# A change to a kernel

A Trainium2 kernel in Tile. Each change is traced through the code before it is run; then its result is given, and at the end why.

## The inputs

From the reference program:

~~~python
kernel_name = 'mk_seq_postln_d1_jaxref_r4_4b3da6'
~~~

The reference program's inputs, by name, type and shape:

~~~text
L0_attn_x: float32 [8, 512, 256]
L0_attn_Wq: float32 [256, 256]
L0_attn_bq: float32 [256]
L0_attn_Wk: float32 [256, 256]
L0_attn_bk: float32 [256]
L0_attn_Wv: float32 [256, 256]
L0_attn_bv: float32 [256]
L0_attn_Wg: float32 [256, 256]
L0_attn_bg: float32 [256]
L0_attn_Wo: float32 [256, 256]
L0_attn_bo: float32 [256]
L0_ffn_gate_w: float32 [16, 256]
L0_ffn_w1: float32 [16, 256, 128]
L0_ffn_w2: float32 [16, 128, 256]
L0_ffn_w3: float32 [16, 256, 128]
L0_ffn_ws1: float32 [256, 256]
L0_ffn_ws2: float32 [256, 256]
L0_ffn_ws3: float32 [256, 256]
~~~

## The kernel

This version passes the check below.

~~~python
import contextlib
from contextlib import ExitStack
import concourse.bass as bass
import concourse.tile as tile
from concourse import mybir
from concourse.masks import make_identity
from concourse._compat import with_exitstack
FP = mybir.dt.float32
FR = mybir.dt.float32r
BF = mybir.dt.bfloat16
I32 = mybir.dt.int32
U32 = mybir.dt.uint32
AF = mybir.ActivationFunctionType
ALU = mybir.AluOpType
AX = mybir.AxisListType
ET = mybir.EngineType
P = 128
EPS = 1e-5
TOPK = 4
NGROUPS = 4
TOPK_GROUPS = 2
HDIM = 16
ROW = 268
PARTS = ((0, 1, 2, 3), (4, 5, 6, 7))
BANKS = dict(pa=2, pt=2, ph=2, pat=1, py=1)
RCHUNK = 8
class Stream:
    def __init__(self, steps):
        self.steps, self.done = steps, False
    def pull(self, time):
        got = 0.0
        while got < time and not self.done:
            try:
                got += next(self.steps)
            except StopIteration:
                self.done = True
        return got
def weave(main, *others):
    owed = [0.0] * len(others)
    while not main.done:
        took = main.pull(1.0)
        for i, (stream, share) in enumerate(others):
            owed[i] += took * share
            if owed[i] > 0:
                owed[i] -= stream.pull(owed[i])
@with_exitstack
def kernel_body(
    ctx: ExitStack,
    tc: tile.TileContext,
    x: bass.AP,
    Wq: bass.AP,
    bq: bass.AP,
    Wk: bass.AP,
    bk: bass.AP,
    Wv: bass.AP,
    bv: bass.AP,
    Wg: bass.AP,
    bg: bass.AP,
    Wo: bass.AP,
    bo: bass.AP,
    gate_w: bass.AP,
    w1: bass.AP,
    w2: bass.AP,
    w3: bass.AP,
    ws1: bass.AP,
    ws2: bass.AP,
    ws3: bass.AP,
    xT: bass.AP,
    out: bass.AP,
):
    nc = tc.nc
    B, S, D = x.shape
    E, _, I = w1.shape
    SI = ws1.shape[1]
    NT = S // P
    KC = D // P
    SC = SI // P
    GS = E // NGROUPS
    assert S == 512 and D == 256 and I == P and SI == 256
    const = ctx.enter_context(tc.tile_pool(name="const", bufs=1))
    wk = ctx.enter_context(tc.tile_pool(name="wk", bufs=1))
    small = ctx.enter_context(tc.tile_pool(name="small", bufs=2))
    moe = ctx.enter_context(tc.tile_pool(name="moe", bufs=2))
    dram = ctx.enter_context(tc.tile_pool(name="dram", bufs=1, space=bass.MemoryType.DRAM))
    psum = ctx.enter_context(tc.tile_pool(name="psum", bufs=1, space=bass.MemoryType.PSUM))
    def ct(name, shape, dt=FP, tag=None):
        return const.tile(shape, dt, tag=tag or name, name=name)
    ident = ct("ident", [P, P])
    make_identity(nc, ident)
    ones_f = ct("ones_f", [P, P])
    nc.gpsimd.memset(ones_f, 1.0)
    low_f = wk.tile([P, P], FP, tag="rq", name="low_f")
    nc.gpsimd.affine_select(
        out=low_f, in_=ones_f, compare_op=ALU.is_gt, fill=0.0, base=0,
        pattern=[[1, P]], channel_multiplier=-1,
    )
    low = ct("low", [P, P], BF)
    nc.vector.tensor_copy(low, low_f)
    ones = ct("ones", [P, P], BF)
    nc.vector.tensor_copy(ones, ones_f)
    mhalf = ct("mhalf", [P, NT])
    nc.gpsimd.memset(mhalf, -0.5)
    blockdiag = ct("blockdiag", [P, P // HDIM, HDIM])
    nc.gpsimd.memset(blockdiag, 0.5)
    nc.gpsimd.affine_select(
        out=blockdiag, in_=blockdiag, compare_op=ALU.is_ge, fill=0.0, base=0,
        pattern=[[-HDIM, P // HDIM], [0, HDIM]], channel_multiplier=1,
    )
    nc.gpsimd.affine_select(
        out=blockdiag, in_=blockdiag, compare_op=ALU.is_ge, fill=0.0, base=HDIM - 1,
        pattern=[[HDIM, P // HDIM], [0, HDIM]], channel_multiplier=-1,
    )
    before = ct("before", [P, NGROUPS, NGROUPS])
    nc.gpsimd.affine_select(
        out=before, in_=ones_f[:, 0 : NGROUPS * NGROUPS].rearrange("p (i j) -> p i j", j=NGROUPS),
        compare_op=ALU.is_gt, fill=0.0, base=0,
        pattern=[[1, NGROUPS], [-1, NGROUPS]], channel_multiplier=0,
    )
    upto = ct("upto", [P, E, E], BF)
    nc.gpsimd.memset(upto, 1.0)
    nc.gpsimd.affine_select(
        out=upto, in_=upto, compare_op=ALU.is_ge, fill=0.0, base=0,
        pattern=[[1, E], [-1, E]], channel_multiplier=0,
    )
    def counted(name, pattern, base, mult, n):
        i = wk.tile([P, n], I32, tag="rq", name=name + "_i")
        nc.gpsimd.iota(i, pattern=pattern, base=base, channel_multiplier=mult)
        f = ct(name, [P, n])
        nc.vector.tensor_copy(f, i)
        return f
    index = counted("index", [[1, E]], 0, 0, E)
    limit_g = ct("limit_g", [P, NGROUPS])
    nc.vector.tensor_scalar(
        limit_g, index[:, 0:NGROUPS], float(TOPK_GROUPS - (NGROUPS - 1)), None, ALU.add
    )
    lane = counted("lane", [[0, 1]], 0, 1, 1)
    second = ct("second", [P, 1])
    nc.vector.tensor_scalar(second, lane, 1.0, None, ALU.min)
    sign = ct("sign", [P, 1])
    nc.vector.tensor_scalar(sign, second, -2.0, 1.0, ALU.mult, ALU.add)
    def split(dst_hi, dst_lo, raw, lo_engine):
        nc.scalar.copy(dst_hi, raw)
        lo_engine.tensor_tensor(dst_lo, raw, dst_hi.bitcast(FP), ALU.subtract)
    def halves(name, parts, width, engine, stage, tag=None):
        raw = wk.tile([P, KC, width], FP, tag=stage, name=f"{name}_raw", bufs=1)
        at = 0
        for src in parts:
            n = src.shape[1]
            nc.sync.dma_start(
                out=raw[:, :, at : at + n], in_=src.rearrange("(c p) n -> p c n", p=P)
            )
            at += n
        hi = ct(name + "_h", [P, KC, width], FR, tag=tag and tag + "_h")
        lo = ct(name + "_l", [P, KC, width], FR, tag=tag and tag + "_l")
        split(hi, lo, raw, engine)
        return hi, lo
    xraws = {}
    xbs = {}
    def load_x(b: int):
        xraws[b] = wk.tile([P, KC, S], FP, tag="xraw", name=f"xraw_{b}")
        nc.sync.dma_start(out=xraws[b], in_=xT[b].rearrange("(c p) s -> p c s", p=P))
    def load_xb(b: int):
        xbs[b] = wk.tile([P, NT, D], FP, tag="xb", name=f"xb_{b}")
        nc.sync.dma_start(out=xbs[b], in_=x[b].rearrange("(t p) d -> p t d", p=P))
    xsplit = {}
    def split_x(b: int, raw):
        xh = wk.tile([P, KC, S], FR, tag="xh", name=f"xh_{b}")
        xl = wk.tile([P, KC, S], FR, tag="xl", name=f"xl_{b}")
        split(xh, xl, raw, nc.vector)
        xsplit[b] = (xh, xl)
    ones2 = wk.tile([2, P], FP, tag="ek", name="ones2")
    nc.gpsimd.memset(ones2, 1.0)
    pair = ct("pair", [2, P], FR)
    nc.vector.tensor_copy(pair, ones2)
    bias = ct("bias", [2, 2 * D], FR)
    bv_diag = ct("bv_diag", [P, KC, P])
    def load_bias():
        raw = wk.tile([2, 2 * D], FP, tag="rq", name="bias_raw")
        nc.sync.dma_start(out=raw[:, 0:D], in_=bk.partition_broadcast(2))
        nc.sync.dma_start(out=raw[:, D:], in_=bo.partition_broadcast(2))
        nc.scalar.copy(bias, raw)
        whole = wk.tile([2, 2 * D], FP, tag="q", name="bias_rest")
        nc.vector.tensor_scalar(whole, raw, second[0:2, :], None, ALU.mult)
        nc.vector.scalar_tensor_tensor(
            bias, bias.bitcast(FP), sign[0:2, :], whole, ALU.mult, ALU.add
        )
        nc.sync.dma_start(
            out=bv_diag.rearrange("p m n -> p (m n)"), in_=bv.partition_broadcast(P)
        )
        nc.vector.tensor_tensor(
            bv_diag, bv_diag,
            blockdiag.rearrange("p h d -> p (h d)").unsqueeze(1).to_broadcast([P, KC, P]),
            ALU.mult,
        )
    load_x(0)
    split_x(0, xraws.pop(0))
    wkv = halves("wkv", (Wk, Wv), 2 * D, nc.vector, "g", tag="wa")
    load_bias()
    wg_ = halves("wg", (Wg,), D, nc.gpsimd, "gl")
    bg_sb = ct("bg_sb", [P, KC])
    nc.sync.dma_start(out=bg_sb, in_=bg.rearrange("(c p) -> p c", p=P))
    nc.vector.tensor_scalar(bg_sb, bg_sb, 0.5, None, ALU.mult)
    wq_ = halves("wq", (Wq,), D, nc.gpsimd, "q")
    bq_sb = ct("bq_sb", [P, KC])
    nc.sync.dma_start(out=bq_sb, in_=bq.rearrange("(c p) -> p c", p=P))
    load_xb(0)
    wo_ = halves("wo", (Wo,), D, nc.gpsimd, "gh")
    load_x(1)
    w13h = ct("w13h", [P, E, KC, 2 * I], FR)
    w13l = ct("w13l", [P, E, KC, 2 * I], FR)
    w2h = ct("w2h", [P, E, D], FR)
    w2l = ct("w2l", [P, E, D], FR)
    def load_experts():
        raws = {}
        for e in range(E + 1):
            if e < E:
                raw = moe.tile([P, KC, 2 * I], FP, tag="by", name=f"w13_raw{e}")
                for n, src in enumerate((w1, w3)):
                    nc.sync.dma_start(
                        out=raw[:, :, n * I : (n + 1) * I],
                        in_=src[e].rearrange("(c p) i -> p c i", p=P),
                    )
                raw2 = moe.tile([P, D], FP, tag="bx", name=f"w2_raw{e}", bufs=3)
                nc.sync.dma_start(out=raw2, in_=w2[e])
                raws[e] = (raw, raw2)
            if e > 0:
                raw, raw2 = raws.pop(e - 1)
                split(w13h[:, e - 1], w13l[:, e - 1], raw, nc.vector)
                split(w2h[:, e - 1], w2l[:, e - 1], raw2, nc.gpsimd)
            yield 1
    gwT = ct("gwT", [P, KC, E])
    def load_gate():
        gw_sb = wk.tile([E, D], FP, tag="rq", name="gw_sb")
        nc.sync.dma_start(out=gw_sb, in_=gate_w)
        pgw = pa("pgw")
        for c in range(KC):
            nc.tensor.transpose(
                pgw[:, c * E : (c + 1) * E], gw_sb[:, c * P : (c + 1) * P], ident[0:E, 0:E]
            )
        nc.vector.tensor_copy(gwT.rearrange("p c e -> p (c e)"), pgw[:, 0 : KC * E])
    x1_d = dram.tile([B, P, NT, D], FP, tag="x1_d", name="x1_d")
    x1T_d = dram.tile([B, P, KC, S], FP, tag="x1T_d", name="x1T_d")
    parts = []
    for n, seqs in enumerate(PARTS):
        ntok = len(seqs) * S
        seg = ntok + P
        tiles = (ntok * TOPK + E * (P - 1)) // P
        tiles += tiles % 2
        parts.append(dict(
            n=n, seqs=seqs, ntok=ntok, seg=seg, tiles=tiles, none=ntok * TOPK + tiles * P,
            xs=dram.tile([E * seg + P, ROW], FP, tag=f"xs{n}", name=f"xs{n}"),
            ys=dram.tile([ntok * TOPK + tiles * P, D], FP, tag=f"ys{n}", name=f"ys{n}"),
            scattered=False, returned=False, silu=n > 0, scale=1.0 if n > 0 else 0.5,
        ))
    part_of = {b: p for p in parts for b in p["seqs"]}
    for p in parts:
        p["start"] = counted(f"start{p['n']}", [[p["seg"], E]], 0, 0, E)
        p["goal"] = counted(
            f"goal{p['n']}", [[P * TOPK, NT], [1, TOPK]], -p["none"], TOPK, NT * TOPK,
        )
        p["spare"] = counted(
            f"spare{p['n']}", [[P, p["tiles"]]], p["ntok"] * TOPK, 1, p["tiles"]
        )
        p["run"] = p["start"]
    empty = ct("empty", [P, ROW])
    nc.gpsimd.memset(empty, 0.0)
    nc.gpsimd.memset(empty[:, D : D + TOPK], -1.0)
    def apart(ins, part, key):
        ins = getattr(ins, "ins", ins)
        group = f"{key}{part['n']}"
        if part.get(key):
            tc.declare_no_dep(ins, group=group, reason="the rows differ")
        part[key] = True
        tc.add_to_no_dep_group(group, ins)
    def mm3(out_ap, terms, start=True):
        n = len(terms)
        for i, ((lh, ll), (rh, rl)) in enumerate(terms):
            for k, (l, r) in enumerate(((lh, rh), (lh, rl), (ll, rh))):
                nc.tensor.matmul(
                    out_ap, l, r,
                    start=(start and i == 0 and k == 0), stop=(i == n - 1 and k == 2),
                )
    def normal_scale(src, name):
        stats = small.tile([P, NT, 6], FP, tag="stats", name=f"stats{name}")
        mv = small.tile([P, NT, 2], FP, tag="mv", name=f"mv{name}")
        for t in range(NT):
            nc.vector.bn_stats(stats[:, t, :], src[:, t, :])
        for t in range(NT):
            nc.vector.bn_aggr(mv[:, t, :], stats[:, t, :])
        rstd = small.tile([P, NT], FP, tag="rstd", name=f"rstd{name}")
        nc.vector.tensor_scalar(rstd, mv[:, :, 1], EPS, None, ALU.add)
        ins = nc.gpsimd.tensor_tensor(rstd, rstd, mhalf, ALU.pow)
        return mv, rstd, ins
    def normalize(dst, src, mv, rstd):
        for t in range(NT):
            nc.vector.tensor_scalar(
                dst[:, t, 0:D], src[:, t, :], mv[:, t, 0:1], rstd[:, t : t + 1],
                ALU.subtract, ALU.mult,
            )
    def pa(name, shape=(P, 512), tag="pa"):
        return psum.tile(list(shape), FP, tag=tag, name=name, bufs=BANKS[tag])
    state = {}
    def keys_values(b: int, t: int):
        st = state[b]
        if t == 0:
            st["k"] = wk.tile([P, NT, D], FP, tag="k", name=f"k_{b}")
            st["v"] = wk.tile([P, NT, KC, P + 1], FP, tag="v", name=f"v_{b}")
            nc.gpsimd.memset(st["v"][:, :, :, P], 1.0)
        xh, xl = xsplit[b]
        pk = pa(f"pk_{b}_{t}")
        cols = slice(t * P, (t + 1) * P)
        mm3(pk, [
            ((xh[:, c, cols], xl[:, c, cols]), (wkv[0][:, c, :], wkv[1][:, c, :]))
            for c in range(KC)
        ])
        nc.tensor.matmul(
            pk[:, 0:D], pair, bias[:, 0:D], start=False, stop=True, skip_group_check=True
        )
        k = st["k"][:, t, :]
        ek = wk.tile([P, D], FP, tag="ek", name=f"ek_{b}_{t}")
        nc.scalar.activation(ek, pk[:, 0:D], AF.Exp)
        nc.scalar.activation(k, pk[:, 0:D], AF.Relu)
        nc.scalar.copy(
            st["v"][:, t, :, 0:P], pk[:, D:].rearrange("p (m n) -> p m n", n=P)
        )
        nc.vector.scalar_tensor_tensor(k, ek, 1.0, k, ALU.min, ALU.add)
    def by_feature(b: int, m: int, w, name):
        xh, xl = xsplit[b]
        ph = pa(f"{name}_{b}_{m}")
        cols = slice(m * P, (m + 1) * P)
        mm3(ph, [
            ((w[0][:, c, cols], w[1][:, c, cols]), (xh[:, c, :], xl[:, c, :]))
            for c in range(KC)
        ])
        return ph
    def gate(b: int, m: int):
        st = state[b]
        if m == 0:
            st["g"] = wk.tile([P, KC, S], FP, tag="g", name=f"g_{b}")
        pg = by_feature(b, m, wg_, "pg")
        nc.scalar.activation(
            st["g"][:, m, :], pg, AF.Tanh, bias=bg_sb[:, m : m + 1], scale=0.5
        )
    def queries(b: int, m: int):
        st = state[b]
        if m == 0:
            st["q"] = wk.tile([P, KC, S], FP, tag="q", name=f"q_{b}")
        pq = by_feature(b, m, wq_, "pq")
        q = st["q"][:, m, :]
        rq = wk.tile([P, S], FP, tag="rq", name=f"rq_{b}_{m}")
        nc.scalar.activation(q, pq, AF.Exp, bias=bq_sb[:, m : m + 1])
        nc.scalar.activation(rq, pq, AF.Relu, bias=bq_sb[:, m : m + 1])
        nc.vector.scalar_tensor_tensor(q, q, 1.0, rq, ALU.min, ALU.add)
    def keys_by_values(b: int):
        st = state[b]
        ks, vs = st.pop("k"), st.pop("v")
        pkv = pa(f"pkv_{b}", (P, KC, P + 1))
        for m in range(KC):
            for t in range(NT):
                nc.tensor.matmul(
                    pkv[:, m, :], ks[:, t, m * P : (m + 1) * P], vs[:, t, m, :],
                    start=(t == 0), stop=(t == NT - 1),
                )
        total = small.tile([P, KC], FP, tag="ksum", name=f"ksum_{b}")
        nc.vector.tensor_copy(total, pkv[:, :, P])
        st["kv"] = wk.tile([P, KC, P], FP, tag="ek", name=f"kvbd_{b}")
        nc.vector.tensor_tensor(
            st["kv"], pkv[:, :, 0:P],
            blockdiag.rearrange("p h d -> p (h d)").unsqueeze(1).to_broadcast([P, KC, P]),
            ALU.mult,
        )
        for m in range(KC):
            nc.vector.scalar_tensor_tensor(
                st["kv"][:, m, :], bv_diag[:, m, :], total[:, m : m + 1], st["kv"][:, m, :],
                ALU.mult, ALU.add,
            )
    def attend(b: int, m: int):
        st = state[b]
        if m == 0:
            st["gh"] = wk.tile([P, KC, S], FR, tag="gh", name=f"gh_{b}")
            st["gl"] = wk.tile([P, KC, S], FR, tag="gl", name=f"gl_{b}")
        pat = pa(f"pat_{b}_{m}")
        nc.tensor.matmul(pat, st["kv"][:, m, :], st["q"][:, m, :], start=True, stop=True)
        g = st["g"][:, m, :]
        nc.vector.scalar_tensor_tensor(g, g, 1.0, pat, ALU.add, ALU.mult)
        split(st["gh"][:, m, :], st["gl"][:, m, :], g, nc.vector)
    def project(b: int, t0: int):
        st, xb = state[b], xbs[b]
        gh, gl = st["gh"], st["gl"]
        po = pa(f"po_{b}_{t0}", (P, 2, D))
        for j in range(2):
            cols = slice((t0 + j) * P, (t0 + j + 1) * P)
            nc.tensor.matmul(po[:, j, :], pair, bias[:, D:], start=True, stop=False)
            mm3(po[:, j, :], [
                ((gh[:, m, cols], gl[:, m, cols]), (wo_[0][:, m, :], wo_[1][:, m, :]))
                for m in range(KC)
            ], start=False)
        nc.vector.tensor_tensor(xb[:, t0 : t0 + 2, :], po, xb[:, t0 : t0 + 2, :], ALU.add)
    def scales(b: int):
        state[b]["scales"] = normal_scale(xbs[b], f"1_{b}")
    def standard(b: int):
        st, part, xb = state[b], part_of[b], xbs[b]
        xe = wk.tile([P, NT, ROW], FP, tag="xe", name=f"xe_{b}", bufs=2)
        nc.vector.tensor_scalar(
            xe[:, :, D + TOPK : D + 2 * TOPK], part["goal"].rearrange("p (t k) -> p t k", k=TOPK),
            float(part["seqs"].index(b) * S * TOPK), None, ALU.add,
        )
        normalize(xe, xb, *st["scales"][:2])
        st["xe"] = xe
        if b + 1 < B:
            load_xb(b + 1)
    def turn_x1(b: int):
        st, xe = state[b], state[b]["xe"]
        tag = "pt" if b in parts[0]["seqs"] else "pa"
        x1T = wk.tile([P, KC, S], FP, tag="gl", name=f"x1T_{b}")
        for c in range(KC):
            pt = pa(f"pt_{b}_{c}", tag=tag)
            for t in range(NT):
                nc.tensor.transpose(
                    pt[:, t * P : (t + 1) * P], xe[:, t, c * P : (c + 1) * P], ident
                )
            nc.scalar.copy(x1T[:, c, :], pt)
        nc.scalar.dma_start(out=x1T_d[b], in_=x1T)
        st["x1T"] = x1T
    def score(b: int):
        st = state[b]
        x1T = st.pop("x1T")
        nc.sync.dma_start(out=x1_d[b], in_=st["xe"][:, :, 0:D])
        pl = pa(f"pl_{b}", (P, NT, E), "pat" if b in parts[0]["seqs"] else "pa")
        for t in range(NT):
            for c in range(KC):
                nc.tensor.matmul(
                    pl[:, t, :], x1T[:, c, t * P : (t + 1) * P], gwT[:, c, :],
                    start=(c == 0), stop=(c == KC - 1),
                )
        top = small.tile([P, NT], FP, tag="top", name=f"top_{b}")
        nc.vector.tensor_reduce(top, pl, AX.X, ALU.max)
        prob = small.tile([P, NT, E], FP, tag="prob", name=f"prob_{b}")
        nc.vector.tensor_tensor(
            prob, pl, top.unsqueeze(2).to_broadcast([P, NT, E]), ALU.subtract
        )
        nc.scalar.activation(prob, prob, AF.Exp)
        st["prob"] = prob
    def groups(b: int):
        st = state[b]
        prob = st["prob"]
        total = small.tile([P, NT], FP, tag="total", name=f"total_{b}")
        nc.vector.tensor_reduce(total, prob, AX.X, ALU.add)
        nc.vector.reciprocal(total, total)
        nc.vector.tensor_tensor(
            prob, prob, total.unsqueeze(2).to_broadcast([P, NT, E]), ALU.mult
        )
        G = NGROUPS
        best = small.tile([P, NT, G], FP, tag="best", name=f"best_{b}")
        nc.vector.tensor_reduce(
            best, prob.rearrange("p t (g s) -> p t g s", s=GS), AX.X, ALU.max
        )
        ge = small.tile([P, NT, G, G], FP, tag="ge", name=f"ge_{b}", bufs=1)
        nc.vector.tensor_tensor(
            ge, best.unsqueeze(2).to_broadcast([P, NT, G, G]),
            best.unsqueeze(3).to_broadcast([P, NT, G, G]), ALU.is_ge,
        )
        nc.vector.tensor_tensor(
            ge, ge, before.unsqueeze(1).to_broadcast([P, NT, G, G]), ALU.mult
        )
        ahead = small.tile([P, NT, G], FP, tag="ahead", name=f"ahead_{b}")
        behind = small.tile([P, NT, G], FP, tag="behind", name=f"behind_{b}")
        nc.vector.tensor_reduce(ahead, ge, AX.X, ALU.add)
        nc.vector.tensor_reduce(behind, ge.rearrange("p t i j -> p t j i"), AX.X, ALU.add)
        nc.vector.tensor_tensor(ahead, ahead, behind, ALU.subtract)
        nc.vector.tensor_tensor(
            ahead, ahead, limit_g.unsqueeze(1).to_broadcast([P, NT, G]), ALU.is_lt
        )
        masked = small.tile([P, NT, E], FP, tag="masked", name=f"masked_{b}")
        nc.vector.tensor_tensor(
            masked.rearrange("p t (g s) -> p t g s", s=GS),
            prob.rearrange("p t (g s) -> p t g s", s=GS),
            ahead.unsqueeze(3).to_broadcast([P, NT, G, GS]), ALU.mult,
        )
        st["masked"] = masked
    def choose(b: int):
        st = state[b]
        masked, xe = st.pop("masked"), st["xe"]
        high = small.tile([P, NT, 8], FP, tag="high", name=f"high_{b}")
        found = small.tile([P, NT, 8], U32, tag="found", name=f"found_{b}")
        for t in range(NT):
            nc.vector.max(high[:, t, :], masked[:, t, :])
        for t in range(NT):
            nc.vector.max_index(found[:, t, :], high[:, t, :], masked[:, t, :])
        nc.vector.tensor_copy(xe[:, :, D : D + TOPK], found[:, :, 0:TOPK])
        pick = small.tile([P, NT, TOPK, E], FP, tag="pick", name=f"pick_{b}", bufs=1)
        nc.vector.tensor_tensor(
            pick, index.unsqueeze(1).unsqueeze(1).to_broadcast([P, NT, TOPK, E]),
            xe[:, :, D : D + TOPK].unsqueeze(3).to_broadcast([P, NT, TOPK, E]), ALU.is_equal,
        )
        sel = small.tile([P, NT, E], BF, tag="sel", name=f"sel_{b}")
        nc.vector.tensor_reduce(sel, pick.rearrange("p t k e -> p t e k"), AX.X, ALU.max)
        st["pick"], st["sel"] = pick, sel
    def rank(b: int):
        st, part = state[b], part_of[b]
        sel, pick, xe, prob = st.pop("sel"), st.pop("pick"), st["xe"], st.pop("prob")
        pr = pa(f"pr_{b}", (P, NT + 1, E), "py" if b in parts[0]["seqs"] else "pa")
        nc.tensor.matmul(
            pr[:, 0:NT, :], low, sel, start=True, stop=False, skip_group_check=True
        )
        for t in range(NT):
            nc.tensor.matmul(
                pr[:, t + 1 :, :], ones, sel[:, t : t + 1, :].to_broadcast([P, NT - t, E]),
                start=False, stop=(t == NT - 1), skip_group_check=True,
            )
        each = small.tile([P, NT, TOPK, E], FP, tag="each", name=f"each_{b}", bufs=1)
        nc.vector.tensor_tensor(
            each, pick, prob.unsqueeze(2).to_broadcast([P, NT, TOPK, E]), ALU.mult
        )
        place = small.tile([P, NT, E], FP, tag="rankd", name=f"place_{b}")
        nc.vector.tensor_tensor(
            place, pr[:, 0:NT, :], part["run"].unsqueeze(1).to_broadcast([P, NT, E]), ALU.add
        )
        half = small.tile([P, NT, TOPK], FP, tag="half", name=f"half_{b}")
        nc.vector.tensor_reduce(half, each, AX.X, ALU.add)
        run = small.tile([P, E], FP, tag="run", name=f"run_{b}")
        nc.vector.tensor_tensor(run, pr[:, NT, :], part["run"], ALU.add)
        part["run"] = run
        nc.vector.tensor_scalar(
            xe[:, :, D + 2 * TOPK : ROW], half, part["scale"], None, ALU.mult
        )
        nc.vector.tensor_tensor(
            each, pick, place.unsqueeze(2).to_broadcast([P, NT, TOPK, E]), ALU.mult
        )
        slot_f = small.tile([P, NT, TOPK], FP, tag="slot_f", name=f"slot_f_{b}")
        nc.vector.tensor_reduce(slot_f, each, AX.X, ALU.add)
        slot = small.tile([P, NT, TOPK], I32, tag="slot", name=f"slot_{b}")
        nc.vector.tensor_copy(slot, slot_f)
        st["slot"] = slot
    def behind(ins):
        return tc.issue_after(getattr(ins, "ins", ins)) if ins else contextlib.nullcontext()
    def dispatch(b: int, t: int):
        st, part = state[b], part_of[b]
        for k in range(TOPK):
            with behind(state[b + 1]["scales"][2] if b + 1 in state and t > 0 else None):
                ins = nc.gpsimd.indirect_dma_start(
                    out=part["xs"][:, :],
                    out_offset=bass.IndirectOffsetOnAxis(
                        ap=st["slot"][:, t, k : k + 1], axis=0
                    ),
                    in_=st["xe"][:, t, :], in_offset=None,
                )
            apart(ins, part, "scattered")
        if t == NT - 1:
            part["sent"] = b
    def next_x(b: int):
        xsplit.pop(b)
        if b + 1 < B:
            split_x(b + 1, xraws.pop(b + 1))
        if b + 2 < B:
            load_x(b + 2)
    def attention():
        load_gate()
        weights_in = load_experts()
        for b in range(B + 2):
            if b < B:
                state[b] = {}
            for step, seq, args, cost in (
                (keys_values, b, (0,), 1300),
                (rank, b - 2, (), 300),
                (keys_values, b, (1,), 1300),
                (dispatch, b - 2, (0,), 0),
                (project, b - 1, (0,), 1300),
                (project, b - 1, (2,), 1300),
                (scales, b - 1, (), 0),
                (dispatch, b - 2, (1,), 0),
                (dispatch, b - 2, (2,), 0),
                (keys_values, b, (2,), 1300),
                (dispatch, b - 2, (3,), 0),
                (keys_values, b, (3,), 1300),
                (gate, b, (0,), 1300),
                (gate, b, (1,), 1300),
                (standard, b - 1, (), 0),
                (turn_x1, b - 1, (), 900),
                (queries, b, (0,), 1300),
                (score, b - 1, (), 1700),
                (queries, b, (1,), 1300),
                (groups, b - 1, (), 0),
                (next_x, b, (), 0),
                (keys_by_values, b, (), 1700),
                (choose, b - 1, (), 0),
                (attend, b, (0,), 850),
                (attend, b, (1,), 850),
            ):
                if 0 <= seq < B:
                    step(seq, *args)
                if cost:
                    yield cost
                    if cost == 1300 and b < 3:
                        next(weights_in, None)
    def experts(part):
        silu = part["silu"]
        n, seg, J = part["n"], part["seg"], part["tiles"]
        run = part["run"]
        st = part["start"]
        run_i = small.tile([P, E], I32, tag="run_i", name=f"run_i{n}", bufs=1)
        nc.vector.tensor_copy(run_i, run)
        cnt = small.tile([P, E], FP, tag="cnt", name=f"cnt{n}", bufs=1)
        nc.vector.tensor_tensor(cnt, run, st, ALU.subtract)
        cnt_i = small.tile([P, E], I32, tag="cnt_i", name=f"cnt_i{n}", bufs=1)
        nc.vector.tensor_scalar(cnt_i, cnt, float(P - 1), None, ALU.add)
        nc.vector.tensor_scalar(cnt_i, cnt_i, 7, None, ALU.logical_shift_right)
        full = small.tile([P, E], FP, tag="full", name=f"full{n}", bufs=1)
        nc.vector.tensor_copy(full, cnt_i)
        pre = small.tile([P, E, E], FP, tag="pick", name=f"pre{n}", bufs=1)
        nc.vector.tensor_tensor(
            pre, upto, full.unsqueeze(1).to_broadcast([P, E, E]), ALU.mult
        )
        upto_n = small.tile([P, E], FP, tag="upto_n", name=f"upto_n{n}", bufs=1)
        nc.vector.tensor_reduce(upto_n, pre, AX.X, ALU.add)
        place = small.tile([P, 2], FP, tag="place", name=f"place{n}", bufs=1)
        junk = small.tile([P, E], FP, tag="junk", name=f"junk{n}", bufs=1)
        nc.vector.scalar_tensor_tensor(
            junk, upto_n, lane, ones_f[:, 0:E], ALU.is_le, ALU.mult, accum_out=place[:, 0:1]
        )
        rest = small.tile([P, E], FP, tag="rest", name=f"rest{n}", bufs=1)
        nc.vector.tensor_scalar(rest, full, -1.0, float(seg // P), ALU.mult, ALU.add)
        nc.vector.scalar_tensor_tensor(
            junk, upto_n, lane, rest, ALU.is_le, ALU.mult, accum_out=place[:, 1:2]
        )
        nc.vector.tensor_scalar(place[:, 0:1], place[:, 0:1], float(E - 1), None, ALU.min)
        nc.vector.tensor_scalar(
            place[:, 1:2], place[:, 1:2], lane, float(E * seg // P), ALU.add, ALU.min
        )
        diag = small.tile([P, 2, J], FP, tag="each", name=f"diag{n}", bufs=1)
        for i in range(2):
            nc.vector.tensor_scalar(diag[:, i, :], ident[:, 0:J], place[:, i : i + 1], None, ALU.mult)
        pd = pa(f"pd{n}", (P, 2, J))
        nc.tensor.matmul(pd, ones_f, diag, start=True, stop=True)
        expert = small.tile([P, J], FP, tag="expert", name=f"expert{n}", bufs=1)
        nc.vector.tensor_copy(expert, pd[:, 0, :])
        table = small.tile([P, 2, J], I32, tag="table", name=f"table{n}", bufs=1)
        nc.vector.tensor_copy(table[:, 0, :], pd[:, 0, :])
        nc.vector.tensor_scalar(table[:, 1, :], pd[:, 1, :], float(P), None, ALU.mult)
        yield 100
        def numbers(ap, engine, top, why):
            _, got = nc.values_load_multi_w_load_instructions(
                ap, engines=(engine,), min_val=0, max_val=top,
                skip_runtime_bounds_check_because=why,
            )
            return got
        ins = nc.sync.dma_start(out=part["xs"][E * seg : E * seg + P, :], in_=empty)
        apart(ins, part, "scattered")
        for e0 in range(0, E, RCHUNK):
            ends = numbers(
                run_i[0:1, e0 : e0 + RCHUNK], ET.SP, E * seg - P,
                "an expert has at most the part's tokens",
            )
            for end in ends:
                ins = nc.sync.dma_start(out=part["xs"][bass.ds(end, P), :], in_=empty)
                apart(ins, part, "scattered")
        yield 100
        rows, picks, xes, hs, acts, aTs = {}, {}, {}, {}, {}, {}
        def fetch(u):
            if 2 * u % RCHUNK == 0:
                j = 2 * u
                m = min(RCHUNK, J - j)
                for i, r in enumerate(numbers(
                    table[0:1, 1, j : j + m], ET.SP, E * seg, "the table is clamped"
                )):
                    rows[j + i] = r
            xes[u] = moe.tile([P, 2, ROW], FP, tag="bx", name=f"bx{n}_{u}", bufs=3)
            for i in range(2):
                nc.sync.dma_start(
                    out=xes[u][:, i, :], in_=part["xs"][bass.ds(rows.pop(2 * u + i), P), :]
                )
        def turn(u):
            xe = xes[u]
            pt = pa(f"ptb{n}_{u}", (P, 2, KC, P), "pt")
            for i in range(2):
                for c in range(KC):
                    nc.tensor.transpose(pt[:, i, c, :], xe[:, i, c * P : (c + 1) * P], ident)
            xh = moe.tile([P, 2, KC, P], FR, tag="bxh", name=f"bxh{n}_{u}", bufs=2)
            nc.scalar.copy(xh, pt)
            xl = moe.tile([P, 2, KC, P], FR, tag="bxl", name=f"bxl{n}_{u}", bufs=2)
            nc.vector.tensor_tensor(xl, pt, xh.bitcast(FP), ALU.subtract)
            hs[u] = (xh, xl)
        def pick_w(w, e, c=None):
            a = w[:, bass.ds(e, 1)] if c is None else w[:, bass.ds(e, 1), c, :]
            return a.rearrange("p e n -> p (e n)")
        def inner(u):
            if 2 * u % RCHUNK == 0:
                j = 2 * u
                m = min(RCHUNK, J - j)
                for i, r in enumerate(numbers(
                    table[0:1, 0, j : j + m], ET.PE, E - 1, "the table is clamped"
                )):
                    picks[j + i] = r
            xh, xl = hs.pop(u)
            xe = xes.pop(u)
            both = [P, 2, TOPK]
            cols = expert[:, 2 * u : 2 * u + 2]
            hit = small.tile(both, FP, tag="hit", name=f"hit{n}_{u}")
            nc.vector.tensor_tensor(
                hit, xe[:, :, D : D + TOPK], cols.unsqueeze(2).to_broadcast(both), ALU.is_equal
            )
            got = small.tile([P, 2, 2, TOPK], FP, tag="got", name=f"got{n}_{u}")
            nc.vector.tensor_tensor(
                got, xe[:, :, D + TOPK : ROW].rearrange("p i (w k) -> p i w k", k=TOPK),
                hit.unsqueeze(2).to_broadcast([P, 2, 2, TOPK]), ALU.mult,
            )
            at = small.tile([P, 2, 2], FP, tag="at", name=f"at{n}_{u}", bufs=3)
            nc.vector.tensor_reduce(at, got, AX.X, ALU.add)
            to = small.tile([P, 2], I32, tag="to", name=f"to{n}_{u}", bufs=4)
            nc.vector.scalar_tensor_tensor(
                to, at[:, :, 0], float(part["none"]), part["spare"][:, 2 * u : 2 * u + 2],
                ALU.add, ALU.min,
            )
            ph = pa(f"ph{n}_{u}", (P, 2, 2, I), "ph")
            for i in range(2):
                e = picks[2 * u + i]
                mm3(ph[:, i].rearrange("p a i -> p (a i)"), [
                    ((xh[:, i, c, :], xl[:, i, c, :]), (pick_w(w13h, e, c), pick_w(w13l, e, c)))
                    for c in range(KC)
                ])
            a = moe.tile([P, 2, I], FP, tag="ba", name=f"ba{n}_{u}", bufs=2)
            if silu:
                nc.scalar.activation(a, ph[:, :, 0, :], AF.Silu)
            else:
                nc.scalar.activation(a, ph[:, :, 0, :], AF.Tanh, scale=0.5)
                nc.vector.scalar_tensor_tensor(a, a, 1.0, ph[:, :, 0, :], ALU.add, ALU.mult)
            for i in range(2):
                nc.vector.scalar_tensor_tensor(
                    a[:, i, :], a[:, i, :], at[:, i, 1:2], ph[:, i, 1, :], ALU.mult, ALU.mult
                )
            acts[u] = (a, to)
        def turn_a(u):
            a, to = acts.pop(u)
            pt = pa(f"patb{n}_{u}", (P, 2, P), "pat")
            for i in range(2):
                nc.tensor.transpose(pt[:, i, :], a[:, i, :], ident)
            ah = moe.tile([P, 2, P], FR, tag="bah", name=f"bah{n}_{u}", bufs=2)
            nc.scalar.copy(ah, pt)
            al = moe.tile([P, 2, P], FR, tag="bal", name=f"bal{n}_{u}", bufs=2)
            nc.vector.tensor_tensor(al, pt, ah.bitcast(FP), ALU.subtract)
            aTs[u] = (ah, al, to)
        def outer(u):
            ah, al, to = aTs.pop(u)
            py = pa(f"py{n}_{u}", (P, 2, D), "py")
            for i in range(2):
                e = picks.pop(2 * u + i)
                mm3(py[:, i, :], [
                    ((ah[:, i, :], al[:, i, :]), (pick_w(w2h, e), pick_w(w2l, e)))
                ])
            y = moe.tile([P, 2, D], FP, tag="by", name=f"by{n}_{u}")
            nc.scalar.copy(y, py)
            for i in range(2):
                ins = nc.gpsimd.indirect_dma_start(
                    out=part["ys"][:, :],
                    out_offset=bass.IndirectOffsetOnAxis(ap=to[:, i : i + 1], axis=0),
                    in_=y[:, i, :], in_offset=None,
                )
                apart(ins, part, "returned")
        U = J // 2
        for u in range(U + 3):
            for v in (range(0, 2) if u == 0 else (u + 1,)):
                if v < U:
                    fetch(v)
            if u < U:
                turn(u)
            if 0 <= u - 1 < U:
                inner(u - 1)
            yield 1300
            if 0 <= u - 2 < U:
                turn_a(u - 2)
            if 0 <= u - 3 < U:
                outer(u - 3)
            yield 1300
    shared_w = {}
    def load_shared():
        shared_w["1"] = halves("ws13", (ws1, ws3), 2 * SI, nc.vector, "xraw", tag="wa")
        shared_w["2"] = halves("ws2", (ws2,), D, nc.vector, "q", tag="wo")
    def shared(b: int):
        ws13, ws2s = shared_w["1"], shared_w["2"]
        raw = wk.tile([P, KC, S], FP, tag="xraw", name=f"sraw_{b}")
        nc.sync.dma_start(out=raw, in_=x1T_d[b])
        xh = wk.tile([P, KC, S], FR, tag="xh", name=f"sh_{b}")
        xl = wk.tile([P, KC, S], FR, tag="xl", name=f"sl_{b}")
        split(xh, xl, raw, nc.vector)
        acc = wk.tile([P, NT, D], FP, tag=("g", "xb", "k", "v")[b % 4], name=f"acc_{b}")
        nc.sync.dma_start(out=acc, in_=x1_d[b])
        yield 1
        gh = wk.tile([P, SC, S], FR, tag="gh", name=f"sgh_{b}")
        gl = wk.tile([P, SC, S], FR, tag="gl", name=f"sgl_{b}")
        for m in range(SC):
            hh = []
            for w in range(2):
                h = pa(f"sh{w}_{b}_{m}")
                cols = slice(w * SI + m * P, w * SI + (m + 1) * P)
                mm3(h, [
                    ((ws13[0][:, c, cols], ws13[1][:, c, cols]), (xh[:, c, :], xl[:, c, :]))
                    for c in range(KC)
                ])
                hh.append(h)
                yield 1300
            a = wk.tile([P, S], FP, tag="rq", name=f"sa_{b}_{m}")
            nc.scalar.activation(a, hh[0], AF.Silu)
            nc.vector.tensor_tensor(a, hh[1], a, ALU.mult)
            split(gh[:, m, :], gl[:, m, :], a, nc.vector)
        for t0 in range(0, NT, 2):
            pz = pa(f"pz_{b}_{t0}", (P, 2, D))
            for j in range(2):
                cols = slice((t0 + j) * P, (t0 + j + 1) * P)
                mm3(pz[:, j, :], [
                    ((gh[:, m, cols], gl[:, m, cols]), (ws2s[0][:, m, :], ws2s[1][:, m, :]))
                    for m in range(SC)
                ])
            nc.vector.tensor_tensor(
                acc[:, t0 : t0 + 2, :], pz, acc[:, t0 : t0 + 2, :], ALU.add
            )
            yield 1300
        accs[b] = acc
    accs = {}
    def finish(b: int):
        part = part_of[b]
        at = part["seqs"].index(b) * S
        acc = accs.pop(b)
        got = part["ys"][at * TOPK : (at + S) * TOPK, :]
        if part is parts[-1]:
            for h in range(2 * NT):
                t, tag = h // 2, ("by", "bxh", "bxl", "bx")[h % 4]
                y = moe.tile(
                    [P, 2, D], FP, tag=tag, name=f"cy_{b}_{h}", bufs=2 + (tag == "bx")
                )
                rows = got[t * P * TOPK : (t + 1) * P * TOPK, :].rearrange(
                    "(p k) d -> p k d", k=TOPK
                )
                k = 2 * (h % 2)
                nc.sync.dma_start(out=y, in_=rows[:, k : k + 2, :])
                nc.gpsimd.tensor_tensor(y[:, 0, :], y[:, 0, :], y[:, 1, :], ALU.add)
                nc.vector.tensor_tensor(acc[:, t, :], acc[:, t, :], y[:, 0, :], ALU.add)
                yield 1
        else:
            for k in range(TOPK):
                nc.gpsimd.dma_start(
                    out=acc, in_=got.rearrange("(t p k) d -> p t k d", k=TOPK, p=P)[:, :, k, :],
                    accum_op=ALU.add,
                )
                yield 1000
        mv, rstd, _ = normal_scale(acc, f"2_{b}")
        yield 1
        normalize(acc, acc, mv, rstd)
        nc.sync.dma_start(out=out[b].rearrange("(t p) d -> p t d", p=P), in_=acc)
        yield 1
    def chain(*steps):
        for g in steps:
            for c in g:
                yield c
    def shared_and_finish(seqs):
        for b in seqs:
            for c in shared(b):
                yield c
            for c in finish(b):
                yield c
    p0, p1 = parts
    A = Stream(attention())
    while p0.get("sent") != p0["seqs"][-1]:
        A.pull(1.0)
    A.pull(6000)
    E0 = Stream(experts(p0))
    weave(A, (E0, 0.9))
    load_shared()
    E1 = Stream(experts(p1))
    early = [b for b in range(B) if b < B - 2]
    S0 = Stream(chain(
        *(chain(shared(b), finish(b) if b in p0["seqs"] else iter(())) for b in early)
    ))
    weave(E0, (S0, 0.3))
    S0.pull(8000)
    weave(E1, (S0, 0.45))
    weave(S0)
    for b in p1["seqs"]:
        weave(Stream(chain(shared(b) if b not in early else iter(()), finish(b))))
_INS = [
    'L0_attn_x', 'L0_attn_Wq', 'L0_attn_bq', 'L0_attn_Wk', 'L0_attn_bk', 'L0_attn_Wv',
    'L0_attn_bv', 'L0_attn_Wg', 'L0_attn_bg', 'L0_attn_Wo', 'L0_attn_bo', 'L0_ffn_gate_w',
    'L0_ffn_w1', 'L0_ffn_w2', 'L0_ffn_w3', 'L0_ffn_ws1', 'L0_ffn_ws2', 'L0_ffn_ws3',
]
_OUTS = [((8, 512, 256), 'float32')]
def kernel(**inputs):
    import numpy as _np
    import concourse.bacc as _bacc
    import concourse.tile as _tile
    from concourse import mybir as _mybir
    from concourse.bass_utils import run_bass_kernel_spmd as _run
    nc = _bacc.Bacc("TRN2", target_bir_lowering=False, num_devices=1)
    arrays, args = {}, []
    given = {name: _np.ascontiguousarray(inputs[name]) for name in _INS}
    given["xT"] = _np.ascontiguousarray(given["L0_attn_x"].transpose(0, 2, 1))
    for name, a in given.items():
        arrays[f"in_{name}_dram"] = a
        args.append(nc.dram_tensor(f"in_{name}_dram", a.shape, _mybir.dt.from_np(a.dtype), kind="ExternalInput").ap())
    for i, (shape, dtype) in enumerate(_OUTS):
        dt = _mybir.dt.from_np(_np.dtype(dtype))
        args.append(nc.dram_tensor(f"out_{i}_dram", shape, dt, kind="ExternalOutput").ap())
    with _tile.TileContext(nc, schedule_with_timeline_sim=True) as tc:
        kernel_body(tc, *args)
    r = _run(nc, [arrays], core_ids=[0])
    got = tuple(r.results[0][f"out_{i}_dram"] for i in range(len(_OUTS)))
    return got[0]
~~~

## The check

Each version is built for the chip and then run in the instruction-level simulator with its race detector on. The run must end, and the outputs must be finite and agree with the reference within bounds. A version can fail by a data race, a semaphore race, a deadlock, NaN or inf, wrong values, a read of memory that it has not written, or a refusal by the build. The simulator fills memory that was never written with NaN and refuses most reads of bytes that still belong to an earlier tile. Tile gives a tile its slot at its first write; tiles of one tag take their slots in the order in which the code first writes them, while other ready work may be reordered; a deadlock over slots is found when the kernel is built. The race detector takes semaphore waits and drains, with what follows from them, as order. Queue order serves between TensorE's matmuls and transposes, except in the row-tile case below; on another engine it does not order a compute instruction's write after an earlier compute instruction's read, whatever the distance. It also counts as data races, when nothing orders them, two engines on one PSUM bank and 32-partition quadrant, reads included; two matmuls from different row tiles of one tiling mode into one bank and quadrant; and two Pool instructions in which different Q7 cores both read or both write the same 16 partitions, the cores being counted from each operand's start partition. A wait on an engine's compute instruction covers its earlier compute instructions. Most reads of SBUF or PSUM bytes last written under another tensor's name are refused, padding included.

## Change 1, to the kernel above

~~~diff
--- before.py
+++ after.py
@@ -305,7 +305,7 @@
         if t == 0:
             st["k"] = wk.tile([P, NT, D], FP, tag="k", name=f"k_{b}")
             st["v"] = wk.tile([P, NT, KC, P + 1], FP, tag="v", name=f"v_{b}")
-            nc.gpsimd.memset(st["v"][:, :, :, P], 1.0)
+            nc.vector.memset(st["v"][:, :, :, P], 1.0)
         xh, xl = xsplit[b]
         pk = pa(f"pk_{b}_{t}")
         cols = slice(t * P, (t + 1) * P)
@@ -471,7 +471,7 @@
         nc.vector.tensor_tensor(
             ahead, ahead, limit_g.unsqueeze(1).to_broadcast([P, NT, G]), ALU.is_lt
         )
-        masked = small.tile([P, NT, E], FP, tag="masked", name=f"masked_{b}")
+        masked = small.tile([P, NT, E], FP, tag="masked", name=f"masked_{b}", bufs=1)
         nc.vector.tensor_tensor(
             masked.rearrange("p t (g s) -> p t g s", s=GS),
             prob.rearrange("p t (g s) -> p t g s", s=GS),
@@ -488,7 +488,7 @@
         for t in range(NT):
             nc.vector.max_index(found[:, t, :], high[:, t, :], masked[:, t, :])
         nc.vector.tensor_copy(xe[:, :, D : D + TOPK], found[:, :, 0:TOPK])
-        pick = small.tile([P, NT, TOPK, E], FP, tag="pick", name=f"pick_{b}", bufs=1)
+        pick = small.tile([P, NT, TOPK, E], BF, tag="pick", name=f"pick_{b}", bufs=1)
         nc.vector.tensor_tensor(
             pick, index.unsqueeze(1).unsqueeze(1).to_broadcast([P, NT, TOPK, E]),
             xe[:, :, D : D + TOPK].unsqueeze(3).to_broadcast([P, NT, TOPK, E]), ALU.is_equal,
@@ -512,7 +512,7 @@
         nc.vector.tensor_tensor(
             each, pick, prob.unsqueeze(2).to_broadcast([P, NT, TOPK, E]), ALU.mult
         )
-        place = small.tile([P, NT, E], FP, tag="rankd", name=f"place_{b}")
+        place = small.tile([P, NT, E], FP, tag="rankd", name=f"place_{b}", bufs=1)
         nc.vector.tensor_tensor(
             place, pr[:, 0:NT, :], part["run"].unsqueeze(1).to_broadcast([P, NT, E]), ALU.add
         )
@@ -532,12 +532,15 @@
         slot = small.tile([P, NT, TOPK], I32, tag="slot", name=f"slot_{b}")
         nc.vector.tensor_copy(slot, slot_f)
         st["slot"] = slot
+    pool_order = {}
     def behind(ins):
         return tc.issue_after(getattr(ins, "ins", ins)) if ins else contextlib.nullcontext()
     def dispatch(b: int, t: int):
         st, part = state[b], part_of[b]
         for k in range(TOPK):
-            with behind(state[b + 1]["scales"][2] if b + 1 in state and t > 0 else None):
+            with behind(pool_order.get("ys")), behind(
+                state[b + 1]["scales"][2] if b + 1 in state and t > 0 else None
+            ):
                 ins = nc.gpsimd.indirect_dma_start(
                     out=part["xs"][:, :],
                     out_offset=bass.IndirectOffsetOnAxis(
@@ -546,6 +549,7 @@
                     in_=st["xe"][:, t, :], in_offset=None,
                 )
             apart(ins, part, "scattered")
+        pool_order["xs"] = ins
         if t == NT - 1:
             part["sent"] = b
     def next_x(b: int):
@@ -569,11 +573,11 @@
                 (project, b - 1, (2,), 1300),
                 (scales, b - 1, (), 0),
                 (dispatch, b - 2, (1,), 0),
+                (keys_values, b, (2,), 1300),
+                (keys_values, b, (3,), 1300),
                 (dispatch, b - 2, (2,), 0),
-                (keys_values, b, (2,), 1300),
+                (gate, b, (0,), 1300),
                 (dispatch, b - 2, (3,), 0),
-                (keys_values, b, (3,), 1300),
-                (gate, b, (0,), 1300),
                 (gate, b, (1,), 1300),
                 (standard, b - 1, (), 0),
                 (turn_x1, b - 1, (), 900),
@@ -607,7 +611,7 @@
         nc.vector.tensor_scalar(cnt_i, cnt_i, 7, None, ALU.logical_shift_right)
         full = small.tile([P, E], FP, tag="full", name=f"full{n}", bufs=1)
         nc.vector.tensor_copy(full, cnt_i)
-        pre = small.tile([P, E, E], FP, tag="pick", name=f"pre{n}", bufs=1)
+        pre = small.tile([P, E, E], BF, tag="pick", name=f"pre{n}", bufs=1)
         nc.vector.tensor_tensor(
             pre, upto, full.unsqueeze(1).to_broadcast([P, E, E]), ALU.mult
         )
@@ -695,18 +699,18 @@
             xe = xes.pop(u)
             both = [P, 2, TOPK]
             cols = expert[:, 2 * u : 2 * u + 2]
-            hit = small.tile(both, FP, tag="hit", name=f"hit{n}_{u}")
+            hit = small.tile(both, FP, tag="hit", name=f"hit{n}_{u}", bufs=3)
             nc.vector.tensor_tensor(
                 hit, xe[:, :, D : D + TOPK], cols.unsqueeze(2).to_broadcast(both), ALU.is_equal
             )
-            got = small.tile([P, 2, 2, TOPK], FP, tag="got", name=f"got{n}_{u}")
+            got = small.tile([P, 2, 2, TOPK], FP, tag="got", name=f"got{n}_{u}", bufs=3)
             nc.vector.tensor_tensor(
                 got, xe[:, :, D + TOPK : ROW].rearrange("p i (w k) -> p i w k", k=TOPK),
                 hit.unsqueeze(2).to_broadcast([P, 2, 2, TOPK]), ALU.mult,
             )
-            at = small.tile([P, 2, 2], FP, tag="at", name=f"at{n}_{u}", bufs=3)
+            at = small.tile([P, 2, 2], FP, tag="at", name=f"at{n}_{u}", bufs=4)
             nc.vector.tensor_reduce(at, got, AX.X, ALU.add)
-            to = small.tile([P, 2], I32, tag="to", name=f"to{n}_{u}", bufs=4)
+            to = small.tile([P, 2], I32, tag="to", name=f"to{n}_{u}", bufs=12)
             nc.vector.scalar_tensor_tensor(
                 to, at[:, :, 0], float(part["none"]), part["spare"][:, 2 * u : 2 * u + 2],
                 ALU.add, ALU.min,
@@ -750,12 +754,14 @@
             y = moe.tile([P, 2, D], FP, tag="by", name=f"by{n}_{u}")
             nc.scalar.copy(y, py)
             for i in range(2):
-                ins = nc.gpsimd.indirect_dma_start(
-                    out=part["ys"][:, :],
-                    out_offset=bass.IndirectOffsetOnAxis(ap=to[:, i : i + 1], axis=0),
-                    in_=y[:, i, :], in_offset=None,
-                )
+                with behind(pool_order.get("xs")):
+                    ins = nc.gpsimd.indirect_dma_start(
+                        out=part["ys"][:, :],
+                        out_offset=bass.IndirectOffsetOnAxis(ap=to[:, i : i + 1], axis=0),
+                        in_=y[:, i, :], in_offset=None,
+                    )
                 apart(ins, part, "returned")
+            pool_order["ys"] = ins
         U = J // 2
         for u in range(U + 3):
             for v in (range(0, 2) if u == 0 else (u + 1,)):
@@ -836,12 +842,22 @@
                 nc.vector.tensor_tensor(acc[:, t, :], acc[:, t, :], y[:, 0, :], ALU.add)
                 yield 1
         else:
-            for k in range(TOPK):
-                nc.gpsimd.dma_start(
-                    out=acc, in_=got.rearrange("(t p k) d -> p t k d", k=TOPK, p=P)[:, :, k, :],
-                    accum_op=ALU.add,
-                )
-                yield 1000
+            for t in range(NT):
+                y = wk.tile(
+                    [P, TOPK, D], FP, tag=("q", "xe", "xe")[t % 3], name=f"cy_{b}_{t}",
+                    bufs=1 + (t % 3 > 0),
+                )
+                nc.sync.dma_start(
+                    out=y,
+                    in_=got[t * P * TOPK : (t + 1) * P * TOPK, :].rearrange(
+                        "(p k) d -> p k d", k=TOPK
+                    ),
+                )
+                nc.vector.tensor_tensor(y[:, 0:2, :], y[:, 0:2, :], y[:, 2:4, :], ALU.add)
+                yield 500
+                for k in range(2):
+                    nc.vector.tensor_tensor(acc[:, t, :], acc[:, t, :], y[:, k, :], ALU.add)
+                yield 500
         mv, rstd, _ = normal_scale(acc, f"2_{b}")
         yield 1
         normalize(acc, acc, mv, rstd)
~~~

### Trace

1. The hunks, in order.
 - `keys_values`: the memset of the ones column of `v` moves from Pool to Vector.
 - `masked` and `place` (tag "rankd") get one slot each.
 - `pick` and `pre` (both tag "pick") become bf16.
 - `dispatch` and `outer` gain issue-order edges through `pool_order` between the Pool scatters to `xs` and to `ys`.
 - `attention`: dispatches 2 and 3 move later.
 - `inner`: `hit` and `got` get 3 slots, `at` 4, `to` 12.
 - `finish` for part 0: four accumulating Pool DMAs become four tile loads into wk tags "q" and "xe", with Vector adds.

2. Vector memset. It writes `st["v"][:, :, :, P]`, fp32 in SBUF, which is legal. The Scalar copy writes columns `0:P`, so the bytes are disjoint. The reader `keys_by_values` is traced after both, and Tile places the cross-engine wait for TensorE.

3. Single slots. `masked_{b}` is written in `groups`, last read by `max_index` in `choose`, and the next `groups` comes an iteration later. `place` is written and read within one `rank`. Each next first write waits only for readers traced earlier, so there is no cycle.

4. bf16 values. `pick` holds 0 or 1. `sel` is a max of those and was already bf16. `each` is fp32, so `pick * place`, with values up to about 16*2176 = 34816 if E is 16, keeps the fp32 value. `pre` is `upto * full`, where `full` is at most 16 for 2048 tokens in tiles of 128. That is exact in bf16, and the sum goes to fp32 `upto_n`. No low-precision accumulation output appears.

5. Space. With E = 16, the removals are 256 (masked), 256 (rankd) and 512 (pick) bytes. The additions are a few padded slots of 8 to 64 bytes, ten small ones and one of 64, so under 500 bytes. The new `y` is 4*256*4 = 4096 bytes. A "q" slot is 2*512*4 = 4096 and an "xe" slot is 4*268*4 = 4288. Nothing grows.

6. Can the issue edges form a cycle? `dispatch` stands behind the latest traced `ys` scatter, and `outer` behind the latest traced `xs` scatter. Both are read from `pool_order` at trace time, so every edge points backwards. Slot waits for "by", "to" and "xe" also point to earlier-traced readers. `pool_order.get` gives None at first and `behind` then returns a null context. The local tile named `behind` lives only inside `groups`. No cycle.

7. Moved dispatches. At loop b they serve seq b-2. `scales(b - 1)` still comes before every dispatch with t > 0, so `state[b + 1]["scales"]` exists; at b = 9, key 8 is not in `state`. `standard(b - 1)` takes an xe slot last used by seq b-3, whose dispatches were traced an iteration earlier. `sent` is still set by t = 3, after `rank(3)`.

8. New tiles in `finish`. Tags for t = 0..3 are q, xe, xe, q, with bufs 1, 2, 2, 1, matching the earlier declarations. `ws2_raw` uses q before, and its split is traced in `load_shared`. The last xe readers are in A, which is finished. The DMA fills all 4096 bytes under the new name before the Vector add. Row t*512 + 4p + k is token t*128 + p, choice k, agreeing with `goal` and with `acc[:, t, :]`. The add `y[:, 0:2] + y[:, 2:4]` followed by two adds sums all four rows. Only the fp32 order changes.

9. Does `finish(0)` get traced before E0 has written the rows it reads? A write traced later would not be waited for. With E = 16, J = (8192+2032)//128 = 79, made 80, so U = 40, and E0 has 86 yields of 1300 after two of 100.

10. Old timing. `sent` is seen at 8100 in loop 5 and the 6000 pull takes 6500, so 4700 + 4*19300 = 81900 remains. E0 gets 73710, which is 57 half-steps. `shared(0)` costs 7801, reached when 0.3T > 7801, at 21 more pulls. The first read thus came after 78 half-steps: `outer` up to u = 35, tiles 0..71.

11. New timing. `sent` is seen at 10700. The pull takes 900+1300+1700+1300+1700 = 6900, leaving 1700 + 77200 = 78900. E0 gets 71010, which is 55 half-steps. The reads follow at 76, 78, 81 and 83 half-steps, with tiles up to 69, 71, 73 and 75 traced. Part 0 was already read before its last tiles, and the first read is now two tiles earlier.

12. Which rows are needed? The t = 0 read takes tokens 0..127 of sequence 0. Within an expert, slots follow token order through `run`, so those tokens lie in its first tile. Total used tiles are about 64 + 8 = 72, and expert 15 with about 512 rows starts near tile 67 or 68, below 69. Tiles after about 72 are empty and write spare rows only. The t = 1 read needs tokens 128..255, about 64 rows in, with tiles up to 71 traced; t = 2 and 3 have more room. It would fail if expert 15 were light, below roughly 300 rows, or the padding unusually large. The drawn counts are not printed. The old k = 0 read took tokens up to 511 at tile 71, so its margin was of similar kind.

13. Later sequences. After `finish(0)`, at 11801 plus 2, S0 enters `shared(1)`, while E0's remaining 31 half-steps give it about 12090. `finish(1)` therefore comes after E0 ends. Part 1's finishes follow `weave(E1, ...)` and `weave(S0)`.

14. Weighing. Slots, dtypes, issue edges and indexing close. The riskiest new access is the t = 0 load from `got`, traced with only tiles 0..69 written. It rests on `part["run"] = run`, which keeps early tokens in each expert's first tile, and on reasonably even expert counts. If that failed, rows never written would be read and NaN or a refused read would follow. The forecast is a pass, with that as the main doubt.

Verdict before the run: it passes the check (chance of passing: 77 in 100).

### Result

The version deadlocked.

~~~text
DeadlockException: Deadlock detected!
Tile xb_6_2483 (needed by I-2484, InstDMACopy from kernel.py::164) is waiting for a slot of tag 'xb' of pool 'wk' (bufs=1); all of that tag's slots are held by xb_5_1844.
Tile ws13_raw_4736 (needed by I-4737, InstDMACopy from kernel.py::149) is waiting for a slot of tag 'xraw' of pool 'wk' (bufs=1); all of that tag's slots are held by xraw_7_1919.
Tile v_7_2815 (needed by I-2816, InstMemset from kernel.py::308) is waiting for a slot of tag 'v' of pool 'wk' (bufs=1); all of that tag's slots are held by v_6_2078.
Tile xe_6_3218 (needed by I-3219, InstTensorScalarPtr from kernel.py::404) is waiting for a slot of tag 'xe' of pool 'wk' (bufs=2); all of that tag's slots are held by xe_4_1838, xe_5_2477.
Tile pre0_1967 (needed by I-1968, InstTensorTensor from kernel.py::615) is waiting for a slot of tag 'pick' of pool 'small' (bufs=1); all of that tag's slots are held by pick_4_1947.
Tile xh_7_2691 (needed by I-2693, InstTensorCopy from kernel.py::142) is waiting for a slot of tag 'xh' of pool 'wk' (bufs=1); all of that tag's slots are held by xh_6_1915.
If the tiles on a line above must be live at the same time, raise bufs= for their tag or give some of them another tag.
  line 917, in kernel: with _tile.TileContext(nc, schedule_with_timeline_sim=True) as tc:
~~~

## Trying a fix

The message has `pre0` waiting for the one "pick" slot, held by `pick_4`. `rank(4)` must still read `pick_4` into `each_4`, but "each" is also a one-slot tag and `diag0`, traced earlier, must be written first; `diag0` depends on `pre0`. That closes the cycle. `xe_4` waits on `rank(4)` too, through `slot_4`. Moving `dispatch` 3 behind `gate` 0 lets `sent` be seen only after `gate` 1. `A.pull(6000)` then takes 900+1300+1700+1300+1700, so the next pull traces `choose(4)` before `experts(p0)` starts. Formerly it stopped after `score(4)`. The start must fall outside `choose(4)` to `rank(4)`. A pull of 3900 stops after `score(4)` again, needs no new slot, and keeps the moved dispatches. `experts(p1)` starts after attention ends, so `pre1` is safe.

~~~diff
--- before.py
+++ after.py
@@ -878,5 +878,5 @@
     while p0.get("sent") != p0["seqs"][-1]:
         A.pull(1.0)
-    A.pull(6000)
+    A.pull(3900)
     E0 = Stream(experts(p0))
     weave(A, (E0, 0.9))
~~~

The pull takes 900+1300+1700, and 4700 of loop 5 remains, as before the change. `pre0` and `diag0` are then traced before `pick_4` and `each_4`, which breaks the cycle at no cost in space. E0 again gets 73710, so the `t = 0` load in `finish(0)` has tiles up to 71 traced. The doubts are the new issue edges, the early reads of `ys`, and anything the deadlock hid; a pass is likelier. Chance of passing: 84 in 100.

The patched version passed the check.

The run confirms that starting `experts(p0)` earlier, relative to attention, removes the deadlock; the patched version was not run on a chip. The patch cures the fault and keeps every hunk, but `choose(4)` no longer comes before E0. The message lists no tile of tag "each"; that link of the cycle is read from the code. The safety still hangs on summed costs: giving `pre` a tag of its own would free it from them. No hunk was tested alone.

## Why change 1 failed

The rule is the stated one: tiles of one tag are first written in the order of the code, so a one-slot tag shared by two streams is safe only if its holder's last reader does not depend on the newcomer. Before the change, E0 started ahead of `choose(4)`. The holder of "pick" was then `pick_3`, and `rank(3)` had already been traced. Only the order and costs of the steps in `attention` and the length of the pull guarded that order.

On a chip. The build stops while the instructions are being ordered, so no program exists and nothing reaches a chip.

The trace in hindsight. The forecast was wrong. Step 11 counted the 6900 correctly but used it only for E0's progress against `finish(0)`. It never asked which A step now precedes `experts(p0)`. Step 4 looked at `pre` and `pick` as dtypes, although step 1 had noted that both use tag "pick".

Step 6 asked only whether the new issue edges form a cycle, and they are not part of this one. Its "No cycle" says nothing of the slots of "pick" and "each". Following `tag="pick"` and `tag="each"`, both `bufs=1`, through `choose`, `rank` and `experts` would have shown the cycle. Step 14 was false in saying that the slots close, and it put the main doubt on the early `got` load instead.

The early `finish(0)` reads of steps 9 to 12 were not the fault. In the patched version, by the count of step 10, E0 again gets 57 half-steps during A, two more than the 55 of the failing version. The pass shows that the reads were good for the drawn inputs with that start; it does not test them with the later one.

To carry over. When a moved step sets the flag that starts another stream, recount where that stream's first tiles are traced. For each bufs=1 tag the two streams share, check that the holder's last reader is traced before the newcomer or, if it is traced later, does not depend on the newcomer, for instance through a second shared tag whose slot goes to the new stream first.
